# A change to a kernel

A Trainium2 kernel in Tile for eight cores. Each change is traced through the code before it is run; then its result is given, and at the end why.

## The inputs

From the reference program:

~~~python
kernel_name = 'mk_adaln_d1_jaxref_r8_90346e'
~~~

The reference program's inputs, by name, type and shape, before any split over the cores:

~~~text
L0_attn_hidden_states: bfloat16 [1, 1024, 256]
L0_attn_Wq: bfloat16 [256, 256]
L0_attn_Wk: bfloat16 [256, 64]
L0_attn_Wv: bfloat16 [256, 64]
L0_attn_Wo: bfloat16 [256, 256]
L0_ffn_gate_w: bfloat16 [60, 256]
L0_ffn_shared_gate_w: bfloat16 [1, 256]
L0_ffn_w13: bfloat16 [60, 352, 256]
L0_ffn_w2: bfloat16 [60, 256, 176]
L0_ffn_se_gate_up_w: bfloat16 [1408, 256]
L0_ffn_se_down_w: bfloat16 [256, 704]
L0_c: bfloat16 [1, 256]
L0_wmod: bfloat16 [256, 1536]
~~~

## The kernel

This version passes the check below.

~~~python
import numpy as np
import ml_dtypes
import concourse.bass as bass
from concourse import mybir
AF = mybir.ActivationFunctionType
ALU = mybir.AluOpType
AX = mybir.AxisListType
BF = mybir.dt.bfloat16
F32 = mybir.dt.float32
I32 = mybir.dt.int32
GROUPS = [list(range(8))]
CAP = 24
NV = 64
SAFE = 336400.0
def input_shard_spec():
    ranks = ("core_a", "core_b", "hbm")
    return {"L0_attn_hidden_states": (None, ranks, None)}
def _consts():
    ident = np.eye(128, dtype=np.float32)
    tri = np.triu(np.ones((128, 128), np.float32), 1)
    p = np.arange(128)
    sel = (p[:, None] == 32 * (p[None, :] // 32) + 16).astype(np.float32)
    row = (p % 32 == 16).astype(np.float32)
    return np.concatenate([ident, tri, sel[:, ::32], 1 - row[:, None], row[:, None]], axis=1).astype(ml_dtypes.bfloat16)
def _rope():
    inv = 1.0 / 10000.0 ** (np.arange(0, 8, 2, dtype=np.float32) / np.float32(8))
    f = np.arange(1024, dtype=np.float32)[:, None] * inv[None, :].astype(np.float32)
    c = np.repeat(np.cos(f), 2, axis=1)
    s = np.repeat(np.sin(f), 2, axis=1)
    s[:, 0::2] *= -1.0
    return np.concatenate([c, s], axis=1).astype(np.float32)
def kernel(tc, ins, outs):
    nc = tc.nc
    x_d = ins["L0_attn_hidden_states"]
    out_d = outs[0]
    wq_d, wk_d, wv_d, wo_d = (ins["L0_attn_W" + n] for n in "qkvo")
    gw_d, sgw_d = ins["L0_ffn_gate_w"], ins["L0_ffn_shared_gate_w"]
    w13_d, w2_d = ins["L0_ffn_w13"], ins["L0_ffn_w2"]
    seg_d, sed_d = ins["L0_ffn_se_gate_up_w"], ins["L0_ffn_se_down_w"]
    c_d, wm_d = ins["L0_c"], ins["L0_wmod"]
    pid_sp = nc.sync.partition_id()
    pid_pl = nc.gpsimd.partition_id()
    cst_d = nc.inline_tensor(_consts(), name="cst")
    rope_d = nc.inline_tensor(_rope(), name="ropetab")
    with (
        tc.sbuf_pool(name="w", bufs=1) as wp,
        tc.sbuf_pool(name="p2", bufs=3) as p2,
        tc.sbuf_pool(name="p4", bufs=4) as p4,
        tc.psum_pool(name="big", bufs=2) as pbig,
        tc.psum_pool(name="acc", bufs=2) as pacc,
        tc.psum_pool(name="tr", bufs=2) as ptr,
        tc.manual_schedule(engines={mybir.EngineType.PE, mybir.EngineType.Activation, mybir.EngineType.DVE, mybir.EngineType.Pool, mybir.EngineType.SP}),
    ):
        def T(shape, dt, name):
            return wp.tile(shape, dt, name=name)
        def BIG():
            return pbig.tile([128, 2, 512], F32, name="big", tag="big")
        def ACC():
            return pacc.tile([128, 512], F32, name="acc", tag="acc")
        def TRB():
            return ptr.tile([128, 8, 128], BF, name="trb", tag="tr")
        def TRF():
            return ptr.tile([128, 512], F32, name="trf", tag="tr")
        x = T([128, 256], BF, "x")
        cT = T([128, 2], BF, "cT")
        wm = T([128, 2, 512], BF, "wm")
        wm2 = T([128, 2, 1024], BF, "wm2")
        cst = T([128, 262], BF, "cst")
        wkv = T([128, 2, 160], BF, "wkv")
        rope = T([128, 16], F32, "rope")
        wq = T([128, 2, 384], BF, "wq")
        w13n = T([128, 8, 3, 256], BF, "w13n")
        wo = T([128, 4, 256], BF, "wo")
        wog = T([128, 4, 256], BF, "wog")
        gwn = T([128, 256], BF, "gwn")
        gwn_zero = T([128, 256], BF, "gwn_zero")
        w2n = T([128, 2, 8, 176], BF, "w2n")
        segn = T([128, 11, 256], BF, "segn")
        sedn = T([128, 2, 704], BF, "sedn")
        ident, tri = cst[:, 0:128], cst[:, 128:256]
        e0 = nc.s_assert_within(pid_sp * 8 - (pid_sp // 7) * 4, 0, 52, skip_runtime_bounds_check_because="rank is at most 7: 56 - 4")
        ex = bass.ds(e0, 8)
        wm_v = wm_d[:, :].rearrange("(k p) n -> p k n", p=128)
        nc.sync.dma_start(out=x[:], in_=x_d[0])
        nc.scalar.dma_start(out=cT[:], in_=c_d[0].rearrange("(k p) -> p k", p=128))
        nc.sync.dma_start(out=cst[:], in_=cst_d[:, :])
        nc.sync.dma_start(out=wm[:], in_=wm_v[:, :, 0:512])
        nc.sync.dma_start(out=wkv[:, :, 0:64], in_=wk_d[:, :].rearrange("(k p) n -> p k n", p=128))
        nc.sync.dma_start(out=wkv[:, :, 64:128], in_=wv_d[:, :].rearrange("(k p) n -> p k n", p=128))
        nc.sync.dma_start(out=wq[:, :, 0:256], in_=wq_d[:, :].rearrange("(k p) n -> p k n", p=128))
        nc.sync.dma_start(out=wm2[:], in_=wm_v[:, :, 512:1536])
        nc.sync.dma_start(out=rope[:], in_=rope_d[bass.ds(pid_sp * 128, 128), :])
        nc.sync.dma_start(out=w13n[:, :, 0, :], in_=w13_d[ex, 0:128, :].rearrange("e r k -> r e k"))
        nc.sync.dma_start(out=w13n[:, :, 1, :], in_=w13_d[ex, 176:304, :].rearrange("e r k -> r e k"))
        zst = T([128, 128], BF, "zst")
        zmv = T([128, 512], BF, "zmv")
        nc.vector.memset(zst[:], 0.0)
        nc.vector.memset(zmv[:], 0.0)
        wps = ACC()
        for _ in range(8):
            nc.tensor.matmul(wps[:], zst[:], zmv[:], start=True, stop=True)
        warm = T([128, 1], F32, "warm")
        nc.vector.memset(warm[:], 0.0)
        nc.scalar.activation(out=warm[:], in_=warm[:], func=AF.Exp)
        mhalf = T([128, 1], F32, "mhalf")
        nc.vector.memset(mhalf[:], -0.5)
        phalf = T([128, 1], F32, "phalf")
        nc.vector.memset(phalf[:], 0.5)
        kpad = T([128, 4, 32], BF, "kpad")
        nc.vector.memset(kpad[:, :, 31:32], 1.0)
        vmine = T([128, 4, 32], BF, "vmine")
        nc.vector.memset(vmine[:, :, 16:32], 0.0)
        nc.vector.memset(vmine[:, :, 16:17], 1.0)
        qpad = T([128, 4, 4, 32], BF, "qpad")
        nc.vector.memset(qpad[:, :, :, 31:32], 0.0)
        e70 = T([128, 1], F32, "e70")
        nc.vector.memset(e70[:], 70.0)
        ones = T([128, 32], BF, "ones")
        nc.vector.memset(ones[:], 1.0)
        kTm = T([128, 130], BF, "kTm")
        nc.vector.memset(kTm[:, 129:130], 0.0)
        nc.vector.memset(w13n[:, :, 2, :], 0.0)
        nc.gpsimd.memset(wo[:], 0.0)
        nc.gpsimd.memset(gwn_zero[:], 0.0)
        lgb = T([128, 65], F32, "lgb")
        ones32 = T([128, 128], F32, "ones32")
        nc.gpsimd.memset(lgb, 0.0)
        nc.gpsimd.memset(lgb[:, 56:60], -1e30)
        nc.gpsimd.memset(ones32[:], 1.0)
        wk_s = wkv[:, :, 0:64].rearrange("p k (g d) -> p k g d", g=4)
        wk_o = wkv[:, :, 128:160].rearrange("p k (g d) -> p k g d", g=4)
        wq_s = wq[:, :, 0:256].rearrange("p k (h d) -> p k h d", h=16)
        wq_o = wq[:, :, 256:384].rearrange("p k (h d) -> p k h d", h=16)
        identf = T([128, 128], F32, "identf")
        rowm = T([128, 6], F32, "rowm")
        ce = T([128, 2], F32, "ce")
        nc.scalar.activation(out=ce[:], in_=cT[:], func=AF.Exp, scale=-1.0)
        def layernorm_stats(src, name, mid=None):
            st = T([128, 6], F32, name + "st")
            nc.vector.bn_stats(st[:], src)
            if mid:
                mid()
            mv = T([128, 2], F32, name + "mv")
            nc.vector.bn_aggr(mv[:], st[:])
            ve = T([128, 1], F32, name + "ve")
            nc.vector.tensor_scalar(ve[:], mv[:, 1:2], 1e-5, None, op0=ALU.add)
            rstd = T([128, 1], F32, name + "rs")
            nc.gpsimd.tensor_tensor(rstd[:], ve[:], mhalf[:, 0:1], op=ALU.pow)
            return mv, rstd
        def normalize(src, mv, rstd, name):
            xn = T([128, 256], F32, name + "xn")
            nc.vector.tensor_scalar(xn[:], src, mv[:, 0:1], rstd[:], op0=ALU.subtract, op1=ALU.mult)
            return xn
        mvA, rstdA = layernorm_stats(x[:], "l1")
        nc.gpsimd.tensor_copy(identf[:], ident)
        nc.gpsimd.tensor_copy(rowm[:], cst[:, 256:262])
        for k in range(2):
            nc.gpsimd.tensor_copy(wk_o[:, k, :, 0:8:2], wk_s[:, k, :, 1:8:2])
            nc.gpsimd.tensor_copy(wk_o[:, k, :, 1:8:2], wk_s[:, k, :, 0:8:2])
        for k in range(2):
            nc.gpsimd.tensor_copy(wq_o[:, k, :, 0:8:2], wq_s[:, k, :, 1:8:2])
            nc.gpsimd.tensor_copy(wq_o[:, k, :, 1:8:2], wq_s[:, k, :, 0:8:2])
        nc.vector.tensor_scalar(ce[:], ce[:], 1.0, None, op0=ALU.add)
        cr = T([128, 2], F32, "cr")
        nc.vector.reciprocal(cr[:], ce[:])
        sc32 = T([128, 2], F32, "sc32")
        nc.vector.tensor_tensor(sc32[:], cr[:], cT[:], op=ALU.mult)
        sc = T([128, 2, 2], BF, "sc")
        nc.vector.tensor_copy(sc[:, 0, :], sc32[:])
        nc.vector.tensor_tensor(sc[:, 1, :], sc32[:], sc[:, 0, :], op=ALU.subtract)
        xnA = normalize(x[:], mvA, rstdA, "l1")
        def mod_cols(w, cols):
            ps = TRF()
            for i, c0 in enumerate(cols):
                for n in range(4):
                    nc.tensor.matmul(ps[:, i:i + 1], w[:, n % 2, c0:c0 + 128], sc[:, n // 2, n % 2:n % 2 + 1], start=(n == 0), stop=(n == 3))
            return ps
        modA = T([128, 4], F32, "modA")
        psm = mod_cols(wm, [0, 128, 256, 384])
        nc.vector.tensor_copy(modA[:, 0:2], psm[:, 0:2])
        nc.vector.tensor_scalar(modA[:, 2:4], psm[:, 2:4], 1.0, None, op0=ALU.add)
        def transpose_mod(xn, mod, name, after=None):
            hh = T([128, 2, 128], BF, name + "hi")
            h32 = T([128, 2, 128], F32, name + "f")
            hl = T([128, 2, 128], BF, name + "lo")
            pss = [TRF(), TRF()]
            for k in range(2):
                nc.tensor.transpose(pss[k][:, 0:128], xn[:, 128 * k:128 * k + 128], identf[:])
            if after:
                after()
            nc.vector.tensor_scalar(h32[:, 0, :], pss[0][:, 0:128], mod[:, 2:3], mod[:, 0:1], op0=ALU.mult, op1=ALU.add)
            nc.scalar.activation(out=h32[:, 1, :], in_=pss[1][:, 0:128], func=AF.Identity, scale=mod[:, 3:4], bias=mod[:, 1:2])
            nc.vector.tensor_copy(hh[:, 0], h32[:, 0])
            nc.vector.tensor_tensor(hl[:, 0], h32[:, 0], hh[:, 0], op=ALU.subtract)
            nc.vector.tensor_copy(hh[:, 1], h32[:, 1])
            nc.vector.tensor_tensor(hl[:, 1], h32[:, 1], hh[:, 1], op=ALU.subtract)
            return hh, hl
        hT, hTl = transpose_mod(xnA, modA, "h1")
        pkv = TRF()
        seq = [(hT, 0), (hT, 1), (hTl, 0), (hTl, 1)]
        for n, (h_, k) in enumerate(seq):
            nc.tensor.matmul(pkv[:, 0:160], h_[:, k, :], wkv[:, k, :], start=(n == 0), stop=(n == 3))
        pq = ACC()
        for n, (h_, k) in enumerate(seq):
            nc.tensor.matmul(pq[:, 0:384], h_[:, k, :], wq[:, k, :], start=(n == 0), stop=(n == 3))
        C, S_ = rope[:, 0:8], rope[:, 8:16]
        pk = pkv[:, 0:64].rearrange("p (g d) -> p g d", g=4)
        pks = pkv[:, 128:160].rearrange("p (g d) -> p g d", g=4)
        kv32 = T([128, 160], F32, "kv32")
        k32 = kv32[:, 0:64].rearrange("p (g d) -> p g d", g=4)
        k32s = kv32[:, 128:160].rearrange("p (g d) -> p g d", g=4)
        kt1 = T([128, 4, 8], F32, "kt1")
        kt2 = T([128, 4, 8], F32, "kt2")
        ksq = T([128, 4, 16], F32, "ksq")
        nc.vector.tensor_copy(kv32[:], pkv[:, 0:160])
        nc.scalar.activation(out=ksq[:], in_=k32, func=AF.Square)
        nc.scalar.copy(out=kpad[:, :, 8:16], in_=k32[:, :, 8:16])
        nc.scalar.copy(out=kpad[:, :, 24:31], in_=k32[:, :, 8:15])
        nc.vector.tensor_tensor(kt1[:], k32[:, :, 0:8], C[:, None, :].broadcast_to([128, 4, 8]), op=ALU.mult)
        nc.vector.tensor_tensor(kt2[:], k32s, S_[:, None, :].broadcast_to([128, 4, 8]), op=ALU.mult)
        nc.vector.tensor_tensor(kpad[:, :, 0:8], kt1[:], kt2[:], op=ALU.add)
        nc.vector.tensor_copy(kpad[:, :, 17:24], kpad[:, :, 1:8])
        with nc.allow_low_precision("norm bound"):
            nc.vector.tensor_reduce(kpad[:, :, 16:17], ksq[:], axis=AX.X, op=ALU.add)
        psk = TRB()
        nc.tensor.transpose(psk[:, 0, :], kpad[:].rearrange("p g d -> p (g d)"), ident)
        km1 = T([128, 1], F32, "km1")
        nc.vector.reduce_max(km1[:], psk[:, 0, :], axis=AX.X)
        nc.vector.tensor_scalar(kTm[:, 0:128], psk[:, 0, :], rowm[:, 4:5], None, op0=ALU.mult)
        nc.vector.tensor_scalar(kTm[:, 128:129], km1[:], rowm[:, 5:6], None, op0=ALU.mult)
        nc.scalar.copy(out=vmine[:, :, 0:16], in_=kv32[:, 64:128].rearrange("p (g d) -> p g d", g=4))
        kT = T([128, 8, 130], BF, "kT")
        vA = T([128, 8, 4, 32], BF, "vA")
        vAf, vmf = vA[:].rearrange("p r g d -> p r (g d)"), vmine[:].rearrange("p g d -> p (g d)")
        with tc.collective(replica_groups=GROUPS, shared_outs=[kT[:]], sems=1, stream="k") as cc:
            inc = cc.remote_dma_broadcast_einops(kT[:], kTm[:], remote_sem=cc.sems[0], repeat="R p f -> S p R f")
            cc.wait_inc(cc.sems[0], inc, acquire=[kT[:]])
        with tc.collective(replica_groups=GROUPS, shared_outs=[vAf], sems=1, stream="v") as cc:
            inc = cc.remote_dma_broadcast_einops(vAf, vmf, remote_sem=cc.sems[0], repeat="R p f -> S p R f")
            cc.wait_inc(cc.sems[0], inc, acquire=[vAf])
        q32 = T([128, 4, 4, 16], F32, "q32")
        q32h = q32[:].rearrange("p g j d -> p (g j) d")
        pq16 = pq[:, 0:256].rearrange("p (h d) -> p h d", h=16)
        pqs = pq[:, 256:384].rearrange("p (h d) -> p h d", h=16)
        qpv = qpad[:].rearrange("p j g d -> p g j d")
        qt1 = T([128, 16, 8], F32, "qt1")
        qt2 = T([128, 16, 8], F32, "qt2")
        qsq = T([128, 16, 16], F32, "qsq")
        qn2 = T([128, 16], F32, "qn2")
        qn = T([128, 16], F32, "qn")
        nc.scalar.copy(out=q32h[:, :, 8:16], in_=pq16[:, :, 8:16])
        nc.scalar.activation(out=qsq[:].rearrange("p h d -> p (h d)"), in_=pq[:, 0:256], func=AF.Square)
        nc.vector.tensor_tensor(qt1[:], pq16[:, :, 0:8], C[:, None, :].broadcast_to([128, 16, 8]), op=ALU.mult)
        nc.vector.tensor_tensor(qt2[:], pqs, S_[:, None, :].broadcast_to([128, 16, 8]), op=ALU.mult)
        nc.vector.tensor_tensor(q32h[:, :, 0:8], qt1[:], qt2[:], op=ALU.add)
        nc.scalar.copy(out=qpv[:, :, :, 0:16], in_=q32[:])
        nc.vector.tensor_reduce(qn2[:], qsq[:], axis=AX.X, op=ALU.add)
        nc.vector.tensor_single_scalar(qn[:].bitcast(I32), qn2[:].bitcast(I32), 1, op=ALU.logical_shift_right)
        nc.vector.tensor_single_scalar(qn[:].bitcast(I32), qn[:].bitcast(I32), 0x1FBD1DF5, op=ALU.add)
        kmx = T([128, 1], F32, "kmx")
        kadd = T([128, 1], F32, "kadd")
        nc.vector.reduce_max(kmx[:], kT[:, :, 128], axis=AX.X)
        nc.vector.tensor_scalar(qpv[:, :, :, 16], qn[:].rearrange("p (g j) -> p g j", g=4), -1.0663, None, op0=ALU.mult)
        nc.vector.tensor_single_scalar(kadd[:].bitcast(I32), kmx[:].bitcast(I32), 1, op=ALU.logical_shift_right)
        nc.vector.tensor_tensor(qpv[:, :, :, 17:31], q32[:, :, :, 1:15], qpv[:, :, :, 1:15], op=ALU.subtract)
        nc.vector.tensor_single_scalar(kadd[:].bitcast(I32), kadd[:].bitcast(I32), 0x1FBD1DF5, op=ALU.add)
        w13T = T([128, 8, 2, 384], BF, "w13T")
        w2A = T([128, 8, 256], BF, "w2A")
        segT = T([128, 2, 11, 128], BF, "segT")
        sedT = T([128, 6, 256], BF, "sedT")
        g32 = T([128, 2, 65], F32, "g32")
        gwm = T([128, 2, 65], F32, "gwm")
        on_act = [True]
        def evac(dst, src):
            if on_act[0]:
                nc.scalar.copy(out=dst, in_=src)
            else:
                nc.vector.tensor_copy(dst, src)
        def fill_gu(i0):
            ps = TRB()
            for i in range(2):
                for k in range(2):
                    for b in range(2):
                        nc.tensor.transpose(ps[:, 4 * i + 2 * k + b, :], w13n[:, i0 + i, b, 128 * k:128 * k + 128], ident)
            evac(w13T[:, i0:i0 + 2, :, 0:256], ps[:].rearrange("p (i k b) c -> p i k (b c)", i=2, k=2))
        def fill_rem(i0, late=False):
            ps = pbig.tile([128, 2, 8, 128], BF, name="bigb", tag="big")[:, 0] if late else TRB()
            for i in range(4):
                for k in range(2):
                    nc.tensor.transpose(ps[:, 2 * i + k, :], w13n[:, i0 + i, 2, 128 * k:128 * k + 128], ident)
            evac(w13T[:, i0:i0 + 4, :, 256:384], ps[:].rearrange("p (i k) c -> p i k c", k=2))
        def fill_w2(dst, i0, defer=False):
            r, c = (128, 0) if dst is w2A else (48, 128)
            ps = pbig.tile([128, 2, 8, 128], BF, name="bigb", tag="big")[:, 0]
            for a in range(4):
                for hh in range(2):
                    nc.tensor.transpose(ps[0:r, 2 * a + hh, :], w2n[:, hh, i0 + a, c:c + r], ident)
            if defer:
                return ps
            if dst is w2B:
                evac(w2B[16 * i0:16 * i0 + 48, :, :].rearrange("p e h -> p (e h)"), ps[0:48].rearrange("p b c -> p (b c)"))
                return
            evac(dst[0:r, i0:i0 + 4, :].rearrange("p e h -> p (e h)"), ps[0:r].rearrange("p b c -> p (b c)"))
        def fill_seg(b0, b1, late=False):
            ps = pbig.tile([128, 2, 8, 128], BF, name="bigb", tag="big")[:, 0] if late else TRB()
            n = b1 - b0
            for k in range(2):
                for b in range(b0, b1):
                    nc.tensor.transpose(ps[:, n * k + b - b0, :], segn[:, b, 128 * k:128 * k + 128], ident)
            evac(segT[:, :, b0:b1, :], ps[:, 0:2 * n, :].rearrange("p (k b) c -> p k b c", k=2))
        def fill_sed(b0, b1):
            ps = pacc.tile([128, 8, 128], BF, name="accb", tag="acc")
            for b in range(b0, b1):
                n = 128 if b < 5 else 64
                for hh in range(2):
                    nc.tensor.transpose(ps[0:n, 2 * (b - b0) + hh, :], sedn[:, hh, 128 * b:128 * b + n], ident)
            return ps
        def evac_sed(b1, ps):
            if b1 == 6:
                evac(sedT[:, 4, :], ps[:, 0:2, :].rearrange("p b c -> p (b c)"))
                evac(sedT[0:64, 5, :], ps[0:64, 2:4, :].rearrange("p b c -> p (b c)"))
            else:
                evac(sedT[:, 0:4, :].rearrange("p b h -> p (b h)"), ps[:].rearrange("p b c -> p (b c)"))
        modB = T([128, 4], F32, "modB")
        gsg = T([128, 512], F32, "gsg")
        gmg = T([128, 512], F32, "gmg")
        grc = T([128, 256], F32, "grc")
        scB = T([128, 2, 2, 128], BF, "scB")
        gab = T([128, 2, 256], F32, "gab")
        ga, gb = gab[:, 0, :], gab[:, 1, :]
        def fill_mod():
            psm2 = mod_cols(wm2, [256, 384, 512, 640])
            nc.vector.tensor_copy(modB[:, 0:2], psm2[:, 0:2])
            nc.vector.tensor_scalar(modB[:, 2:4], psm2[:, 2:4], 1.0, None, op0=ALU.add)
        gps = []
        def gate_floor(n):
            g, sg, mg = gab[:, n, :], gsg[:, 256 * n:256 * n + 256], gmg[:, 256 * n:256 * n + 256]
            nc.gpsimd.tensor_scalar(sg, g, 0.0, 2.0, op0=ALU.is_ge, op1=ALU.mult)
            nc.gpsimd.tensor_scalar(sg, sg, -1.0, None, op0=ALU.add)
            nc.gpsimd.tensor_tensor(mg, g, sg, op=ALU.mult)
            nc.gpsimd.tensor_scalar(mg, mg, 0.25, None, op0=ALU.max)
            nc.gpsimd.tensor_tensor(g, mg, sg, op=ALU.mult)
        def fill_gates(h):
            if h == 0:
                gps.append(TRF())
            ps = gps[0]
            for n in range(4):
                nc.tensor.matmul(ps[:, 256 * h:256 * h + 256], scB[:, n // 2, n % 2, :], wm2[:, n % 2, 768 * h:768 * h + 256], start=(n == 0), stop=(n == 3))
            if h == 0:
                return
            gf_ = gab[:].rearrange("p n c -> p (n c)")
            nc.vector.tensor_copy(gf_, ps[:])
            gate_floor(0)
            nc.gpsimd.tensor_tensor(wog[:], wo[:], ga[:, None, :].broadcast_to([128, 4, 256]), op=ALU.mult)
        def gate_recip(n):
            c = slice(256 + 64 * n, 320 + 64 * n)
            nc.vector.reciprocal(grc[:, 64 * n:64 * n + 64], gmg[:, c])
        gcs = T([128, 65], F32, "gcs")
        gct = T([128, 65], F32, "gct")
        sbB = T([128, 2, 128], F32, "sbB")
        def fill_gw():
            ps = TRB()
            for k in range(2):
                nc.tensor.transpose(ps[:, k, :], gwn[:, 128 * k:128 * k + 128], ident)
            nc.vector.tensor_copy(g32[:], ps[:, 0:2, 0:65])
            for k in range(2):
                nc.gpsimd.tensor_scalar(gwm[:, k, :], g32[:, k, :], modB[:, 2 + k:3 + k], None, op0=ALU.mult)
            nc.gpsimd.tensor_copy(sbB[:], modB[:, 0:2, None].broadcast_to([128, 2, 128]))
        def fill_gate_consts(n):
            ps = TRF()
            for k in range(2):
                nc.tensor.matmul(ps[:, 0:65], sbB[:, k, :] if n else ones32[:], (g32 if n else gwm)[:, k, :], start=(k == 0), stop=(k == 1))
            if n:
                nc.vector.tensor_tensor(gct[:], ps[:, 0:65], lgb, op=ALU.add)
            else:
                nc.vector.tensor_copy(gcs[:], ps[:, 0:65])
        flag = T([1, 1], I32, "flag")
        qmx = T([128, 1], F32, "qmx")
        ksm = T([128, 1], F32, "ksm")
        def fill_flag_a():
            nc.vector.reduce_max(qmx[:], qn[:], axis=AX.X)
            nc.vector.reduce_sum(ksm[:], kTm[:, 0:128], axis=AX.X)
            nc.vector.tensor_tensor(ksm[:], ksm[:], ksm[:], op=ALU.mult)
        def fill_flag_b():
            ft = T([1, 4], F32, "ft")
            ps = TRF()
            for n, v in enumerate((qmx, kadd, ksm)):
                nc.tensor.transpose(ps[0:1, 128 * n:128 * n + 128], v[:], identf[:])
            nc.vector.reduce_max(ft[:, 0:2], ps[0:1, 0:256].rearrange("p (n t) -> p n t", n=2), axis=AX.X)
            nc.vector.reduce_sum(ft[:, 2:3], ps[0:1, 256:384], axis=AX.X)
            nc.gpsimd.tensor_tensor(ft[:, 0:2], ft[:, 0:2], ft[:, 0:2], op=ALU.mult)
            nc.gpsimd.tensor_scalar(ft[:, 1:2], ft[:, 1:2], 1.48, None, op0=ALU.mult)
            nc.gpsimd.tensor_scalar(ft[:, 2:3], ft[:, 2:3], 5.3 / 16384, None, op0=ALU.mult)
            nc.gpsimd.tensor_tensor(ft[:, 1:2], ft[:, 1:2], ft[:, 2:3], op=ALU.add)
            nc.gpsimd.tensor_tensor(ft[:, 0:1], ft[:, 0:1], ft[:, 1:2], op=ALU.mult)
            nc.gpsimd.tensor_scalar(flag[:], ft[:, 0:1], SAFE, None, op0=ALU.is_gt)
        def pre_warm(n, w=512):
            for _ in range(n):
                nc.tensor.matmul(wps[:, 0:w], zst[:], zmv[:, 0:w], start=True, stop=True)
        wps = ACC()
        pre_warm(4)
        psw = TRB()
        for i in range(2):
            for k in range(2):
                for b in range(2):
                    nc.tensor.transpose(psw[:, 4 * i + 2 * k + b, :], w13n[:, i, b, 128 * k:128 * k + 128], ident)
        pre_warm(1)
        psq0 = pbig.tile([128, 2, 8, 128], BF, name="bigb", tag="big")[:, 0]
        nc.tensor.transpose(psq0[:, 0, :], qpad[:, 0].rearrange("p g d -> p (g d)"), ident)
        qT0 = T([128, 128], BF, "qT0")
        nc.scalar.copy(out=qT0[:], in_=psq0[:, 0, :])
        psq = TRB()
        for j in range(1, 4):
            nc.tensor.transpose(psq[:, j, :], qpad[:, j].rearrange("p g d -> p (g d)"), ident)
        qT = T([128, 4, 128], BF, "qT")
        on_act[0] = False
        pre_warm(1, 256)
        kTf = T([128, 8, 128], BF, "kTf")
        for hf in range(2):
            nc.vector.tensor_scalar(kTf[:, 4 * hf:4 * hf + 4], kT[:, 4 * hf:4 * hf + 4, 0:128], kadd[:], None, op0=ALU.add)
        nc.vector.tensor_copy(qT[:, 1:4], psq[:, 1:4])
        evac(w13T[:, 0:2, :, 0:256], psw[:].rearrange("p (i k b) c -> p i k (b c)", i=2, k=2))
        nc.gpsimd.tensor_scalar(gwn[:], gwn_zero[:], kadd[:], 0.0, op0=ALU.mult, op1=ALU.mult)
        nc.sync.dma_start(out=gwn[0:56, :], in_=gw_d[0:56, :])
        nc.sync.dma_start(out=gwn[60:64, :], in_=gw_d[56:60, :])
        nc.sync.dma_start(out=gwn[64:65, :], in_=sgw_d[:, :])
        wo_v = wo_d[:, :].rearrange("(g j d) n -> g d j n", g=4, j=4)
        for g in range(4):
            nc.sync.dma_start(out=wo[32 * g:32 * g + 16, :, :], in_=wo_v[g])
        nc.sync.dma_start(out=segn[:, 0:5, :], in_=seg_d[0:640, :].rearrange("(b p) k -> p b k", p=128))
        nc.sync.dma_start(out=segn[:, 5:10, :], in_=seg_d[704:1344, :].rearrange("(b p) k -> p b k", p=128))
        nc.sync.dma_start(out=segn[0:64, 10, :], in_=seg_d[640:704, :])
        nc.sync.dma_start(out=segn[64:128, 10, :], in_=seg_d[1344:1408, :])
        nc.sync.dma_start(out=w13n[0:48, :, 2, :], in_=w13_d[ex, 128:176, :].rearrange("e r k -> r e k"))
        nc.sync.dma_start(out=w13n[64:112, :, 2, :], in_=w13_d[ex, 304:352, :].rearrange("e r k -> r e k"))
        nc.sync.dma_start(out=sedn[:], in_=sed_d[:, :].rearrange("(k p) f -> p k f", p=128))
        for hh in range(2):
            nc.sync.dma_start(out=w2n[:, hh], in_=w2_d[ex, 128 * hh:128 * hh + 128, :].rearrange("e h i -> h e i"))
        hA = [T([128, 2, 256], BF, "hA%d" % p) for p in range(4)]
        hB = [T([128, 2, 192], BF, "hB%d" % p) for p in range(4)]
        w2B = T([128, 4, 256], BF, "w2B")
        iota_i = T([128, CAP * NV], I32, "iota_i")
        iota1 = T([128, CAP, NV], BF, "iota1")
        nc.gpsimd.tensor_copy(scB[:].rearrange("p n k c -> p (n k) c"), sc[:].rearrange("p n k -> p (n k)")[:, :, None].broadcast_to([128, 4, 128]))
        nc.gpsimd.iota(iota_i[:], pattern=[[1, CAP], [0, NV]], base=1, channel_multiplier=0)
        nc.gpsimd.tensor_copy(iota1[:].rearrange("p s e -> p (s e)"), iota_i[:])
        nc.gpsimd.memset(w2B[:], 0.0)
        for p in range(4):
            nc.gpsimd.memset(hA[p][:, 0, 192:256], 0.0)
            nc.gpsimd.memset(hB[p][:], 0.0)
        OT = ACC()
        pat = ACC()
        On = T([128, 4, 128], BF, "On")
        def norm_a(j):
            otc = p2.tile([128, 128], F32, name="otc", tag="otc")
            nc.vector.tensor_copy(otc[:], OT[:, 128 * j:128 * j + 128])
            return otc
        def norm_l(otc):
            ps = TRF()
            nc.tensor.matmul(ps[:, 0:4], otc[:], rowm[:, 0:4], start=True, stop=True)
            r4 = p2.tile([128, 4], F32, name="r4", tag="r4")
            h4 = p2.tile([128, 2, 4], BF, name="h4", tag="h4")
            rb = p2.tile([128, 2, 4, 32], BF, name="rb", tag="rb")
            nc.vector.tensor_scalar(r4[:], ps[:, 0:4], 1e-36, None, op0=ALU.max)
            nc.vector.reciprocal(r4[:], r4[:])
            nc.vector.tensor_copy(h4[:, 0], r4[:])
            nc.vector.tensor_tensor(h4[:, 1], r4[:], h4[:, 0], op=ALU.subtract)
            nc.vector.tensor_copy(rb[:], h4[:, :, :, None].broadcast_to([128, 2, 4, 32]))
            return rb
        def norm_b(dst, otc, rb):
            ps = TRF()
            for n in range(2):
                nc.tensor.matmul(ps[:, 0:128], rb[:, n].rearrange("p g d -> p (g d)"), ident, start=(n == 0), stop=(n == 1))
            nc.vector.tensor_tensor(dst, otc[:], ps[:, 0:128], op=ALU.mult)
        def proj(j):
            nc.tensor.matmul(px[:, 0:256], On[:, j, :], wog[:, j, :], start=(j == 0), stop=(j == 3))
        def pv(j, kh, Ps):
            for k4 in range(4):
                kt = 4 * kh + k4
                for g in range(4):
                    nc.tensor.matmul(OT[32 * g:32 * g + 32, 128 * j:128 * j + 128], vA[:, kt, g, :], Ps[g // 2][:, g % 2, 128 * k4:128 * k4 + 128],
                                     start=(kt == 0), stop=(kt == 7), tile_position=(0, 32 * g))
                if j == 3:
                    for g in range(4):
                        nc.tensor.matmul(pat[32 * g:32 * g + 32, 384:512], ones[:], Ps[g // 2][:, g % 2, 128 * k4:128 * k4 + 128],
                                         start=(kt == 0), stop=(kt == 7), tile_position=(0, 32 * g))
        def keep_warm(n):
            for _ in range(n):
                nc.tensor.matmul(pat[:, 256:512], zst[:], zmv[:, 0:256], start=True, stop=True)
        def scores(q, kh, gp):
            sps = BIG()
            for k4 in range(4):
                for a in range(2):
                    r = slice(64 * gp + 32 * a, 64 * gp + 32 * a + 32)
                    nc.tensor.matmul(sps[:, a, 128 * k4:128 * k4 + 128], kTf[r, 4 * kh + k4, :], q[r, :],
                                     start=True, stop=True, tile_position=(64 * gp + 32 * a, 0))
            P = p4.tile([128, 2, 512], BF, name="P", tag="P")
            nc.scalar.activation(out=P[:], in_=sps[:], func=AF.Exp, scale=0.25, bias=e70[:])
            return P
        nrm = {}
        Ps = {}
        def N(step, j):
            def run():
                if step == "l":
                    nrm[j] = (nrm[j], norm_l(nrm[j]))
                else:
                    norm_b(On[:, j, :], *nrm[j])
            return run
        def PV(u):
            def run():
                pv(u // 2, u % 2, Ps.pop(u))
                if u % 2 == 1 and u < 7:
                    nrm[u // 2] = norm_a(u // 2)
            return run
        F = lambda f, *a: (lambda: f(*a))
        work = [
            [],
            [F(fill_gu, 2), F(keep_warm, 1)],
            [F(fill_gu, 4), F(keep_warm, 1)],
            [PV(0), fill_mod],
            [F(fill_gu, 6)],
            [PV(1), fill_gw],
            [N("l", 0), F(fill_seg, 0, 4)],
            [PV(2), F(fill_gates, 0)],
            [F(fill_gates, 1), N("b", 0)],
            [PV(3), F(fill_gate_consts, 0), fill_flag_a],
            [N("l", 1), F(fill_seg, 4, 8)],
            [PV(4), F(fill_gate_consts, 1)],
            [N("b", 1), F(fill_rem, 0)],
            [PV(5), fill_flag_b, F(gate_floor, 1)],
            [N("l", 2)],
            [PV(6), N("b", 2)],
        ]
        for v in range(16):
            Ps.setdefault(v // 2, []).append(scores(qT[:, v // 4, :] if v >= 4 else qT0[:], v // 2 % 2, v % 2))
            for f in work[v]:
                f()
        on_act[0] = True
        fill_w2(w2B, 0)
        PV(7)()
        rl = T([128, 128], F32, "rl")
        nc.vector.reciprocal(rl[:], pat[:, 384:512])
        flag_v = nc.values_load(flag[0:1, 0:1], min_val=0, max_val=1)
        with tc.If(flag_v > 0):
            qj = T([128, 4, 32], BF, "qj")
            qTj = T([128, 128], BF, "qTj")
            mxj = T([128, 4], F32, "mxj")
            Onj = T([128, 128], BF, "Onj")
            acO = T([128, 128], F32, "acO")
            acL = T([128, 128], F32, "acL")
            kTk = T([128, 128], BF, "kTk")
            vAk = T([128, 4, 32], BF, "vAk")
            Pk = T([128, 4, 128], BF, "Pk")
            def q_transposed():
                ps = TRB()
                nc.tensor.transpose(ps[:, 0, :], qj[:].rearrange("p g d -> p (g d)"), ident)
                nc.vector.tensor_copy(qTj[:], ps[:, 0, :])
            with tc.For_i(0, 4, 1) as jv:
                nc.vector.tensor_copy(qj[:], qpad[:, bass.ds(jv, 1), :, :].rearrange("p o g d -> p (o g) d"))
                nc.vector.memset(qj[:, :, 16:17], 0.0)
                q_transposed()
                for g in range(4):
                    sps = BIG()
                    r = slice(32 * g, 32 * g + 32)
                    for hf in range(2):
                        nc.tensor.matmul(sps[:, hf, :], qTj[r, :], kTf[r, 4 * hf:4 * hf + 4, :].rearrange("p r t -> p (r t)"),
                                         start=True, stop=True, tile_position=(32 * g, 0))
                    nc.vector.reduce_max(mxj[:, g:g + 1], sps[:].rearrange("p a b -> p (a b)"), axis=AX.X)
                nc.vector.tensor_scalar(qj[:, :, 31], mxj[:], -1.0, None, op0=ALU.mult)
                q_transposed()
                nc.vector.memset(acO[:], 0.0)
                nc.vector.memset(acL[:], 0.0)
                with tc.For_i(0, 8, 1) as kv:
                    nc.vector.tensor_copy(kTk[:], kTf[:, bass.ds(kv, 1), :].rearrange("p o t -> p (o t)"))
                    nc.vector.tensor_copy(vAk[:], vA[:, bass.ds(kv, 1), :, :].rearrange("p o g d -> p (o g) d"))
                    sps = [BIG(), BIG()]
                    for g in range(4):
                        r = slice(32 * g, 32 * g + 32)
                        nc.tensor.matmul(sps[g // 2][:, g % 2, 0:128], kTk[r, :], qTj[r, :], start=True, stop=True, tile_position=(32 * g, 0))
                    for n in range(2):
                        nc.scalar.activation(out=Pk[:, 2 * n:2 * n + 2, :], in_=sps[n][:, :, 0:128], func=AF.Exp, scale=0.25, bias=e70[:])
                    for g in range(4):
                        nc.tensor.matmul(OT[32 * g:32 * g + 32, 384:512], vAk[:, g, :], Pk[:, g, :], start=True, stop=True, tile_position=(0, 32 * g))
                    for g in range(4):
                        nc.tensor.matmul(pat[32 * g:32 * g + 32, 384:512], ones[:], Pk[:, g, :], start=True, stop=True, tile_position=(0, 32 * g))
                    nc.vector.tensor_tensor(acO[:], acO[:], OT[:, 384:512], op=ALU.add)
                    nc.vector.tensor_tensor(acL[:], acL[:], pat[:, 384:512], op=ALU.add)
                nc.vector.reciprocal(rl[:], acL[:])
                nc.vector.tensor_tensor(Onj[:], acO[:], rl[:], op=ALU.mult)
                nc.vector.tensor_copy(On[:, bass.ds(jv, 1), :].rearrange("p o t -> p (o t)"), Onj[:])
            nc.vector.tensor_copy(OT[:, 384:512], acO[:])
        nc.vector.tensor_tensor(On[:, 3, :], OT[:, 384:512], rl[:], op=ALU.mult)
        px = TRF()
        for j in range(3):
            proj(j)
        w2mid = fill_w2(w2B, 4, defer=True)
        proj(3)
        nc.scalar.copy(out=w2B[64:112, :, :].rearrange("p e h -> p (e h)"), in_=w2mid[0:48].rearrange("p b c -> p (b c)"))
        w2early = fill_w2(w2A, 0, defer=True)
        x1 = T([128, 256], F32, "x1")
        wrm = ACC()
        def idle_warm(n):
            for _ in range(n):
                nc.tensor.matmul(wrm[:, 0:256], zst[:], zmv[:, 0:256], start=True, stop=True)
        nc.vector.tensor_tensor(x1[:], px[:, 0:256], x[:], op=ALU.add)
        pst = [TRF(), TRF()]
        for k in range(2):
            nc.tensor.transpose(pst[k][:, 0:128], x1[:, 128 * k:128 * k + 128], identf[:])
        x1T = T([128, 2, 128], F32, "x1T")
        for k in range(2):
            nc.scalar.copy(out=x1T[:, k], in_=pst[k][:, 0:128])
        fill_w2(w2A, 4)
        mvB, rstdB = layernorm_stats(x1[:], "l2")
        plg = TRF()
        for k in range(2):
            nc.tensor.matmul(plg[:, 0:65], x1T[:, k, :], gwm[:, k, :], start=(k == 0), stop=(k == 1))
        fill_rem(4, True)
        fill_seg(8, 11, True)
        idle_warm(3)
        nmean = T([128, 1], F32, "nmean")
        nc.vector.tensor_scalar(nmean[:], mvB[:, 0:1], -1.0, None, op0=ALU.mult)
        nc.vector.tensor_copy(w2A[:, 0:4, :].rearrange("p e h -> p (e h)"), w2early.rearrange("p b c -> p (b c)"))
        lr = T([128, 65], F32, "lr")
        lg = T([128, 65], F32, "lg")
        nc.vector.scalar_tensor_tensor(lr[:], gcs[:], nmean[:], plg[:, 0:65], op0=ALU.mult, op1=ALU.add)
        nc.vector.scalar_tensor_tensor(lg[:], lr[:], rstdB[:], gct[:], op0=ALU.mult, op1=ALU.add)
        top8 = T([128, 8], F32, "top8")
        nc.vector.max(top8[:], lg[:, 0:NV])
        mask = T([128, NV], BF, "mask")
        nc.vector.tensor_scalar(mask[:], lg[:, 0:NV], top8[:, 3:4], None, op0=ALU.is_ge)
        nm1 = T([128, 1], F32, "nm1")
        nc.gpsimd.tensor_scalar(nm1[:], top8[:, 0:1], -1.0, None, op0=ALU.mult)
        xn2 = T([128, 256], BF, "xn2")
        nc.vector.tensor_scalar(xn2[:], x1[:], mvB[:, 0:1], rstdB[:], op0=ALU.subtract, op1=ALU.mult)
        ex_ = T([128, NV], F32, "ex_")
        se = T([128, 1], F32, "se")
        sgz = T([128, 1], F32, "sgz")
        nc.scalar.activation(out=sgz[:], in_=lg[:, 64:65], func=AF.Exp, scale=-1.0)
        nc.scalar.activation(out=ex_[:], in_=lg[:, 0:NV], func=AF.Exp, bias=nm1[:], accum_out=se[:])
        ppos = TRF()
        nc.tensor.matmul(ppos[:, 0:NV], tri, mask[:], start=True, stop=True)
        psx = TRB()
        for k in range(2):
            nc.tensor.transpose(psx[:, k, :], xn2[:, 128 * k:128 * k + 128], ident)
        h2T = T([128, 2, 128], BF, "h2T")
        idle_warm(3)
        for k in range(2):
            nc.scalar.activation(out=h2T[:, k, :], in_=psx[:, k, :], func=AF.Identity, scale=modB[:, 2 + k:3 + k], bias=modB[:, k:k + 1])
        posp = T([128, NV], BF, "posp")
        nc.vector.scalar_tensor_tensor(posp[:], ppos[:, 0:NV], 1.0, mask[:], op0=ALU.add, op1=ALU.mult)
        S = T([128, CAP, NV], BF, "S")
        for hf in range(2):
            hs_ = slice(32 * hf, 32 * hf + 32)
            nc.vector.tensor_tensor(S[:, :, hs_], iota1[:, :, hs_], posp[:, None, hs_].broadcast_to([128, CAP, 32]), op=ALU.is_equal)
        rse = T([128, 1], F32, "rse")
        nc.vector.reciprocal(rse[:], se[:])
        cw = T([128, NV], BF, "cw")
        nc.vector.scalar_tensor_tensor(cw[:], ex_[:], rse[:], mask[:], op0=ALU.mult, op1=ALU.mult)
        Sw1 = T([128, 8, 2, 64], BF, "Sw1")
        Sw2 = T([128, 4, 2, 64], BF, "Sw2")
        def combine_weights(h):
            cwv = cw[:].rearrange("p (r h i) -> p h i r", h=2, i=4)[:, h, :, :, None].broadcast_to([128, 4, 8, 8])
            for b in range(3):
                src = S[:, 8 * b:8 * b + 8, :].rearrange("p s (r h i) -> p h i r s", h=2, i=4)[:, h]
                if b == 2 - 2 * h:
                    dst = Sw2[:, :, h, :]
                else:
                    dst = Sw1[:, 4 * h:4 * h + 4, b - h, :]
                nc.gpsimd.tensor_tensor(dst.rearrange("p i (r s) -> p i r s", s=8), src, cwv, op=ALU.mult)
        ov = T([128, NV], BF, "ov")
        nc.gpsimd.tensor_single_scalar(ov[:], posp[:], CAP + 0.5, op=ALU.is_gt)
        ovn = T([1, NV], I32, "ovn")
        ovt = T([1, 1], I32, "ovt")
        combine_weights(0)
        combine_weights(1)
        xs = [T([128, 8, 8 * CAP], BF, "xs%d" % k) for k in range(2)]
        xin = [T([128, 8, 8 * CAP], BF, "xin%d" % k) for k in range(2)]
        disp = tc.collective(replica_groups=GROUPS, shared_outs=[xin[0][:], xin[1][:]], sems=2, stream="d")
        cc = disp.__enter__()
        incs = []
        Sv = S[:].rearrange("p s e -> p e s")
        for k in range(2):
            for rp in range(2):
                if k == 0:
                    bg = BIG()
                    big = [bg[:, 0], bg[:, 1]]
                elif rp == 0:
                    big = [ACC()[:], ACC()[:]]
                else:
                    big = [TRF()[:], TRF()[:]]
                for n in range(2):
                    r2 = 2 * rp + n
                    nc.tensor.matmul(big[n][:, 0:16 * CAP].rearrange("p (e s) -> p e s", s=CAP), xn2[:, 128 * k:128 * k + 128], Sv[:, 16 * r2:16 * r2 + 16, :], start=True, stop=True)
                if k == 0:
                    pieces = [(bg[:, :, 0:16 * CAP].rearrange("p a (r f) -> p a r f", r=2), xs[k][:, 4 * rp:4 * rp + 4, :].rearrange("p (a r) f -> p a r f", a=2), rp)]
                else:
                    pieces = [(big[n][:, 0:16 * CAP].rearrange("p (r f) -> p r f", r=2), xs[k][:, 4 * rp + 2 * n:4 * rp + 2 * n + 2, :], n) for n in range(2)]
                for src, dst, on_scalar in pieces:
                    if not on_scalar:
                        nc.vector.tensor_scalar(dst, src, modB[:, 2 + k:3 + k], modB[:, k:k + 1], op0=ALU.mult, op1=ALU.add)
                    else:
                        nc.scalar.activation(out=dst, in_=src, func=AF.Identity, scale=modB[:, 2 + k:3 + k], bias=modB[:, k:k + 1])
            incs.append(cc.remote_dma_broadcast_einops(xin[k][:], xs[k][:], remote_sem=cc.sems[k], rearrange="R p S f -> S p R f"))
        for k in range(2):
            cc.wait_inc(cc.sems[k], incs[k], acquire=[xin[k][:]])
        disp.__exit__(None, None, None)
        nc.scalar.activation(out=warm[:], in_=se[:], func=AF.Silu)
        wrm = ACC()
        nc.vector.tensor_scalar(sgz[:], sgz[:], 1.0, None, op0=ALU.add)
        sgate = T([128, 1], F32, "sgate")
        nc.vector.reciprocal(sgate[:], sgz[:])
        gT = BIG()
        uT = BIG()
        gf = gT[:].rearrange("p a b -> p (a b)")
        uf = uT[:].rearrange("p a b -> p (a b)")
        for b in range(5):
            for k in range(2):
                nc.tensor.matmul(gf[:, 128 * b:128 * b + 128], segT[:, k, b, :], h2T[:, k, :], start=(k == 0), stop=(k == 1))
        for k in range(2):
            nc.tensor.matmul(uf[:, 640:768], segT[:, k, 10, :], h2T[:, k, :], start=(k == 0), stop=(k == 1))
        for b in range(5):
            for k in range(2):
                nc.tensor.matmul(uf[:, 128 * b:128 * b + 128], segT[:, k, 5 + b, :], h2T[:, k, :], start=(k == 0), stop=(k == 1))
        pov = uT[:, 1, 256:512]
        nc.tensor.matmul(pov[0:1, 0:NV], ones[:, 0:1], ov[:], start=True, stop=True)
        sed0 = fill_sed(0, 4)
        sed1 = fill_sed(4, 6)
        on_act[0] = False
        gate_recip(0)
        nc.vector.tensor_copy(ovn[:], pov[0:1, 0:NV])
        nc.vector.reduce_max(ovt[:], pov[0:1, 0:NV], axis=AX.X)
        evac_sed(4, sed0)
        evac_sed(6, sed1)
        on_act[0] = True
        sgs = T([128, 768], BF, "sgs")
        hs = T([128, 768], BF, "hs")
        nc.scalar.activation(out=sgs[:, 0:640], in_=gf[:, 0:640], func=AF.Silu)
        nc.scalar.activation(out=sgs[0:64, 640:768], in_=uf[0:64, 640:768], func=AF.Silu)
        nc.vector.tensor_tensor(hs[0:64, 640:768], sgs[0:64, 640:768], uf[64:128, 640:768], op=ALU.mult)
        nc.vector.tensor_tensor(hs[:, 0:640], sgs[:, 0:640], uf[:, 0:640], op=ALU.mult)
        SwTa = T([128, 8, 128], BF, "SwTa")
        SwTb = T([128, 4, 128], BF, "SwTb")
        def sw_transpose():
            ps = TRB()
            for i in range(4):
                nc.tensor.transpose(ps[:, i, :], Sw2[:, i].rearrange("p b f -> p (b f)"), ident)
            for i in range(4):
                nc.tensor.transpose(ps[:, 4 + i, :], Sw1[:, i].rearrange("p b f -> p (b f)"), ident)
            nc.scalar.copy(out=SwTa[:], in_=ps[:])
        def sw_transpose_last():
            ps = TRB()
            for i in range(4):
                nc.tensor.transpose(ps[:, i, :], Sw1[:, 4 + i].rearrange("p b f -> p (b f)"), ident)
            nc.vector.tensor_copy(SwTb[:], ps[:, 0:4])
        sw_transpose()
        NS = 8 * CAP
        oo = [T([128, n, 256], BF, "oo%d" % n_) for n_, n in enumerate((6, 3, 3))]
        rr = [T([128, n, 256], BF, "rr%d" % n_) for n_, n in enumerate((6, 3, 3))]
        piece = ((0, 0), (0, 3), (1, 0), (2, 0))
        def exp_a(p):
            if p == 0:
                g, u = ACC()[:], ACC()[:]
            else:
                gu = BIG()
                g, u = gu[:, 0], gu[:, 1]
            rem = TRF()
            for t, dst in ((0, g), (2, rem[:]), (1, u)):
                for a in range(2):
                    i = p + 4 * a
                    o = dst[:, NS * a:NS * a + NS].rearrange("p (b r s) -> p b r s", b=3, r=8)
                    for k in range(2):
                        mv = xin[k][:, :, CAP * i:CAP * i + CAP].rearrange("p r (b s) -> p b r s", b=3)
                        nc.tensor.matmul(o, w13T[:, i, k, 128 * t:128 * t + 128], mv, start=(k == 0), stop=(k == 1))
            sgA = p2.tile([128, 2 * NS], BF, name="sgA", tag="sgA")
            sgB = p2.tile([48, 2 * NS], BF, name="sgB", tag="sgB")
            nc.scalar.activation(out=sgA[:], in_=g[:, 0:2 * NS], func=AF.Silu)
            nc.scalar.activation(out=sgB[:], in_=rem[0:48, 0:2 * NS], func=AF.Silu)
            nc.vector.tensor_tensor(hA[p][:, :, 0:NS], sgA[:].rearrange("p (a c) -> p a c", a=2), u[:, 0:2 * NS].rearrange("p (a c) -> p a c", a=2), op=ALU.mult)
            for a in range(2):
                nc.vector.tensor_tensor(hB[p][64 * a:64 * a + 48, a, :], sgB[:, NS * a:NS * a + NS], rem[64:112, NS * a:NS * a + NS], op=ALU.mult)
        def exp_b(p):
            o, cb = oo[piece[p][0]], piece[p][1]
            po1 = ACC()
            po2 = ACC()
            fA, fB = hA[p][:].rearrange("p a c -> p (a c)"), hB[p][:].rearrange("p a c -> p (a c)")
            for a, c, cB in ((0, 0, 0), (1, 320, 256)):
                nc.tensor.matmul(po1[:, 256 * a:256 * a + 256], fA[:, c:c + 128], w2A[:, p + 4 * a, :], start=True, stop=False)
                nc.tensor.matmul(po1[:, 256 * a:256 * a + 256], fB[:, cB:cB + 128], w2B[:, p, :], start=False, stop=True)
            for a, c in ((0, 128), (1, 192)):
                nc.tensor.matmul(po2[:, 0:256], fA[:, c:c + 128], w2A[:, p + 4 * a, :], start=(a == 0), stop=False)
            nc.tensor.matmul(po2[:, 0:256], fB[:, 128:256], w2B[:, p, :], start=False, stop=True)
            nc.scalar.copy(out=o[:, cb:cb + 2, :].rearrange("p a f -> p (a f)"), in_=po1[:])
            nc.vector.tensor_copy(o[:, cb + 2, :], po2[:, 0:256])
        def shared_down(ps, b0, b1):
            for b in range(b0, b1):
                m = 128 if b < 5 else 64
                nc.tensor.matmul(ps[:, 0:256], hs[0:m, 128 * b:128 * b + 128], sedT[0:m, b, :], start=(b == 0), stop=(b == 5))
        def send(h):
            with tc.collective(replica_groups=GROUPS, shared_outs=[rr[h][:]], sems=1, stream="r%d" % h) as cc:
                inc = cc.remote_dma_broadcast_einops(rr[h][:], oo[h][:], remote_sem=cc.sems[0], rearrange="R (h S s) i f -> S (h R s) i f", sizes={"s": 8, "h": 2})
                cc.wait_inc(cc.sems[0], inc, acquire=[rr[h][:]])
        exp_a(0)
        gate_recip(2)
        exp_a(1)
        for p in range(4):
            if 0 < p < 3:
                exp_a(p + 1)
            exp_b(p)
            if p > 0:
                send(p - 1)
            if p == 2:
                sw_transpose_last()
                shb = BIG()
                psh = shb[:, 0]
                shared_down(psh, 0, 4)
            if p == 3:
                shared_down(psh, 4, 6)
            if p == 0:
                gate_recip(1)
            if p == 1:
                gate_recip(3)
                x1g = T([128, 256], F32, "x1g")
                nc.gpsimd.tensor_tensor(grc[:], grc[:], gsg[:, 256:512], op=ALU.mult)
                nc.gpsimd.tensor_tensor(x1g[:], x1[:], grc[:], op=ALU.mult)
        z = T([128, 256], F32, "z")
        zs = T([128, 2, 256], BF, "zs")
        nc.vector.scalar_tensor_tensor(z[:], psh[:, 0:256], sgate[:], x1g[:], op0=ALU.mult, op1=ALU.add)
        nc.scalar.copy(out=zs[:, 0], in_=z[:])
        nc.vector.tensor_tensor(zs[:, 1], z[:], zs[:, 0], op=ALU.subtract)
        pc = ACC()
        def term(p, b):
            w = (SwTa[:, 4 + p, :], SwTb[:, p, :], SwTa[:, p, :])[b]
            return w, rr[piece[p][0]][:, piece[p][1] + b, :]
        terms = [term(p, b) for b in (2, 0, 1) for p in range(3)] + [(ident, zs[:, 0])] + [term(3, b) for b in (2, 0, 1)] + [(ident, zs[:, 1])]
        for n, (w, m) in enumerate(terms):
            nc.tensor.matmul(pc[:, 0:256], w, m, start=(n == 0), stop=(n == len(terms) - 1))
        ovt_v = nc.values_load(ovt[0:1, 0:1], min_val=0, max_val=128)
        with tc.If(ovt_v > 0):
            cwo = T([128, NV], F32, "cwo")
            nc.vector.tensor_tensor(cwo[:], cw[:], ov[:], op=ALU.mult)
            wb = T([128, 3, 256], BF, "wb")
            w2b_ = T([128, 2, 176], BF, "w2b_")
            wbT = T([128, 2, 384], BF, "wbT")
            w2bT = T([128, 2, 256], BF, "w2bT")
            sgo = T([128, 256], BF, "sgo")
            ho = T([128, 256], BF, "ho")
            yt = T([128, 256], F32, "yt")
            cwe = T([128, 1], F32, "cwe")
            nc.vector.memset(wb[:, 2, :], 0.0)
            with tc.For_i(0, NV, 1) as v:
                cnt = nc.values_load(ovn[0:1, bass.ds(v, 1)], min_val=0, max_val=128)
                with tc.If(cnt > 0):
                    e = nc.s_assert_within(v - (v // 60) * 4, 0, 59, skip_runtime_bounds_check_because="v is below 64: 63 - 4")
                    one = bass.ds(e, 1)
                    for dst, r0, n in ((wb[:, 0, :], 0, 128), (wb[:, 1, :], 176, 128), (wb[0:48, 2, :], 128, 48), (wb[64:112, 2, :], 304, 48)):
                        nc.sync.dma_start(out=dst, in_=w13_d[one, r0:r0 + n, :].rearrange("e r k -> (e r) k"))
                    nc.sync.dma_start(out=w2b_[:], in_=w2_d[one, :, :].rearrange("e (hh p) i -> p (e hh) i", p=128))
                    ps = TRB()
                    for k in range(2):
                        for b in range(3):
                            nc.tensor.transpose(ps[:, 3 * k + b, :], wb[:, b, 128 * k:128 * k + 128], ident)
                    nc.vector.tensor_copy(wbT[:].rearrange("p k c -> p (k c)"), ps[:, 0:6, :].rearrange("p b c -> p (b c)"))
                    ps = TRB()
                    for hh in range(2):
                        nc.tensor.transpose(ps[:, hh, :], w2b_[:, hh, 0:128], ident)
                        nc.tensor.transpose(ps[0:48, 2 + hh, :], w2b_[:, hh, 128:176], ident)
                    nc.vector.tensor_copy(w2bT[:, 0, :], ps[:, 0:2, :].rearrange("p b c -> p (b c)"))
                    nc.vector.tensor_copy(w2bT[0:48, 1, :], ps[0:48, 2:4, :].rearrange("p b c -> p (b c)"))
                    gu = BIG()
                    for t, o in ((0, gu[:, 0, 0:128]), (2, gu[:, 0, 128:256]), (1, gu[:, 1, 0:128])):
                        for k in range(2):
                            nc.tensor.matmul(o, wbT[:, k, 128 * t:128 * t + 128], h2T[:, k, :], start=(k == 0), stop=(k == 1))
                    nc.scalar.activation(out=sgo[:], in_=gu[:, 0, 0:256], func=AF.Silu)
                    nc.vector.tensor_tensor(ho[:, 0:128], sgo[:, 0:128], gu[:, 1, 0:128], op=ALU.mult)
                    nc.vector.tensor_tensor(ho[0:48, 128:256], sgo[0:48, 128:256], gu[64:112, 0, 128:256], op=ALU.mult)
                    po = ACC()
                    nc.tensor.matmul(po[:, 0:256], ho[:, 0:128], w2bT[:, 0, :], start=True, stop=False)
                    nc.tensor.matmul(po[:, 0:256], ho[0:48, 128:256], w2bT[0:48, 1, :], start=False, stop=True)
                    nc.vector.tensor_copy(cwe[:], cwo[:, bass.ds(v, 1)])
                    nc.vector.tensor_scalar(yt[:], po[:, 0:256], cwe[:], None, op0=ALU.mult)
                    nc.vector.tensor_tensor(pc[:, 0:256], pc[:, 0:256], yt[:], op=ALU.add)
        yo = T([128, 256], BF, "yo")
        nc.vector.tensor_tensor(yo[:], pc[:, 0:256], gb, op=ALU.mult)
        every = T([128, 8, 256], BF, "every")
        hv = [slice(0, 64), slice(64, 128)]
        with tc.collective(replica_groups=GROUPS, shared_outs=[every[:]], sems=2, stream="o") as cc:
            incs = [cc.remote_dma_broadcast_einops(every[h], yo[h], remote_sem=cc.sems[n], repeat="R p f -> S p R f") for n, h in enumerate(hv)]
            for n, h in enumerate(hv):
                cc.wait_inc(cc.sems[n], incs[n], acquire=[every[h]])
        for h in hv:
            nc.scalar.dma_start(out=out_d[0].rearrange("(r p) f -> p r f", p=128)[h], in_=every[h])
~~~

## The check

Each version is built for the chip and then run in the instruction-level simulator with its race detector on. The run must end, and the outputs must be finite and agree with the reference within bounds. A version can fail by a data race, a semaphore race, a deadlock, NaN or inf, wrong values, a read of memory that it has not written, or a refusal by the build. The simulator fills memory that was never written with NaN and refuses most reads of bytes that still belong to an earlier tile. Tile gives a tile its slot at its first write; tiles of one tag take their slots in the order in which the code first writes them, while other ready work may be reordered; a deadlock over slots is found when the kernel is built.

## Change 1, to the kernel above

~~~diff
--- before.py
+++ after.py
@@ -535,9 +535,14 @@
             Ps.setdefault(v // 2, []).append(scores(qT[:, v // 4, :] if v >= 4 else qT0[:], v // 2 % 2, v % 2))
             for f in work[v]:
                 f()
+        fill_w2(w2B, 0)
         on_act[0] = True
-        fill_w2(w2B, 0)
         PV(7)()
+        px = TRF()
+        for j in range(3):
+            proj(j)
+        w2mid = fill_w2(w2B, 4, defer=True)
+        nc.scalar.copy(out=w2B[64:112, :, :].rearrange("p e h -> p (e h)"), in_=w2mid[0:48].rearrange("p b c -> p (b c)"))
         rl = T([128, 128], F32, "rl")
         nc.vector.reciprocal(rl[:], pat[:, 384:512])
         flag_v = nc.values_load(flag[0:1, 0:1], min_val=0, max_val=1)
@@ -589,13 +594,10 @@
                 nc.vector.tensor_tensor(Onj[:], acO[:], rl[:], op=ALU.mult)
                 nc.vector.tensor_copy(On[:, bass.ds(jv, 1), :].rearrange("p o t -> p (o t)"), Onj[:])
             nc.vector.tensor_copy(OT[:, 384:512], acO[:])
+            for j in range(3):
+                proj(j)
         nc.vector.tensor_tensor(On[:, 3, :], OT[:, 384:512], rl[:], op=ALU.mult)
-        px = TRF()
-        for j in range(3):
-            proj(j)
-        w2mid = fill_w2(w2B, 4, defer=True)
         proj(3)
-        nc.scalar.copy(out=w2B[64:112, :, :].rearrange("p e h -> p (e h)"), in_=w2mid[0:48].rearrange("p b c -> p (b c)"))
         w2early = fill_w2(w2A, 0, defer=True)
         x1 = T([128, 256], F32, "x1")
         wrm = ACC()
~~~

### Trace

1. Hunk by hunk.
 - Hunk 1 moves `fill_w2(w2B, 0)` ahead of `on_act[0] = True`. It then adds, after `PV(7)()`, `px = TRF()`, `proj(0..2)`, `w2mid = fill_w2(w2B, 4, defer=True)` and the ScalarE copy into `w2B[64:112]`. Tags touched: "big" and "tr".
 - Hunk 2 adds `proj(0..2)` inside `tc.If(flag_v > 0)` after the loop, and removes the old `px`, projections, `w2mid` and copy from after the If. `proj(3)` stays after `On[:, 3, :]`.

2. `fill_w2(w2B, 0)` under `on_act[0] == False`. `dst is w2B`, so r, c = 48, 128, and `evac(w2B[0:48], ps[0:48])` now runs as VectorE `tensor_copy`, bf16 PSUM to SBUF. Both operands start at partition 0, a shape of 48 x 1024. VectorE reads PSUM of any dtype. Legal, and `w2B` was zeroed by gpsimd before it.

3. The second copy writes `w2B[64:112]` from `w2mid[0:48]`: the same line as before, only earlier. `16 * i0` with i0=4 would be 64 as well. Its bytes are read later by `exp_b`. Closed.

4. Slots of "big" (bufs 2). Writes run: scores v=14, v=15, `fill_w2(w2B,0)`, `w2mid`. Scores tiles are released by the Exp activations; the w2B tile by the VectorE copy. `w2mid` takes the slot of scores 15, whose Exp is on ScalarE before anything that waits on it. In the If, `BIG()` needs slots: both earlier tiles have their readers already issued before the If. That is easier than the old order. Afterwards `w2early` is deferred, as before, and its reader is a VectorE copy after `fill_w2(w2A, 4)`; two big tiles are live there, then `fill_rem(4, True)` takes the third. Its transposes wait for a slot, at the latest until w2early's copy, which on VectorE follows `layernorm_stats` and `nmean`. Those do not depend on `fill_rem`. The sequence is unchanged by the diff.

5. Slots of "tr" (bufs 2). `px` is now first written before the If and held until the `x1` add after it. Inside the If, `q_transposed` calls `TRB()` twice per trip; each is released by `tensor_copy(qTj)`. With `px` in one slot, one remains: every `TRB` waits only for its previous copy. Does the loop need two at once? The first `ps` is dead after its copy, before the second call. No cycle. After the If, `pst = [TRF(), TRF()]` needs two: one slot free, the other after the `x1` add reads `px`. The transposes need `x1` anyway.

6. Readers of `On[:, 0..2]`. Who has written them before the early `proj`? `N("b", 0)` at v=8, `N("b", 1)` at v=12, `N("b", 2)` at v=15. All precede. `wog` comes from `fill_gates(1)` at v=8. So the first group is fed.

7. Accumulation in `px`: `proj(j)` has `start=(j == 0)`, `stop=(j == 3)`. Normal path: j=0 clears and overwrites, j=1, 2 add, then `proj(3)` adds. Does anything else clear that bank between? The PSUM page of the Trainium skill says a first matmul clears the whole 2 KiB bank on the quadrants written. `px` is alone in its tr bank while live; `w2mid` transposes are in a big bank, OT and pat in acc banks. So the partial sum survives.

8. Flag path: the loop rewrites `On[:, jv]` for jv 0 to 3 through VectorE. The added `proj(0)` inside the If restarts with `start=True`, clearing and overwriting all 256 columns, then 1 and 2 add the repaired values. After it, `On[:, 3]` is made from OT and `rl`, and `proj(3)` adds. Correct value on the chip either way. Is the group left open across the If a build refusal? `stop` has no hardware effect by the same page, and no printed line checks it.

9. Ordering hazards: loop writes of `On` against earlier projection reads, and the second `proj` against the first, fall to tracked On and px tiles; both projections are on PE. `rl` reads `pat[:, 384:512]` after PV(7), while `fill_flag_b` has long been issued. `values_load(flag)` is unaffected.

10. VectorE queue: the w2B evacuation precedes `rl`, and waits on PE transposes issued before PV(7); PE transposes wait for scores-14 Exp. `norm_b(2)` on VectorE comes earlier and waits for its PE matmul, issued earlier. ScalarE copy of `w2mid` waits for PE work after `proj(2)`, needing `N("b",2)`. No backward edge.

11. Weighing: the riskiest access is the projection group opened before the If. `start=(j == 0)` in the repeated `proj` gives the flag path the right sum on the chip, and the lone bank closes the normal one. A tr slot held across the If is met by sequential release. The forecast is a pass, with residual doubt over a tile live through the control-flow block.

Verdict before the run: it passes the check (chance of passing: 83 in 100).

### Result

The version deadlocked.

~~~text
concourse.bass_interp.DeadlockException: Deadlock detected!
Tile trb_987 (needed by I-973, BassTileLoopBlock from kernel.py::563) is waiting for a slot of tag 'tr' of pool 'tr' (bufs=2); only 1 of that tag's slots is held (by trf_933), but this control-flow block can't start until as many are free as its body uses.
If the tiles on a line above must be live at the same time, raise bufs= for their tag or give some of them another tag.
Core 0 deadlocked waiting for tile slot trb_987 (space=PSUM, bytes=262144, tag=Some("tr_tr_114")) in instruction I-973
Core 0, ins I-1047, InstTensorCopy from kernel.py::596 deadlocked waiting for instruction I-1034, InstMatmult from kernel.py::588 to complete in instruction I-1047
Core 0, ins I-1047, InstTensorCopy from kernel.py::596 deadlocked waiting for instruction I-1042, InstTensorTensor from kernel.py::591 to complete in instruction I-1047
Core 0, ins I-1047, InstTensorCopy from kernel.py::596 deadlocked waiting for instruction I-1037, InstMatmult from kernel.py::588 to complete in instruction I-1047
Core 0, ins I-1047, InstTensorCopy from kernel.py::596 deadlocked waiting for instruction I-1010, InstMemset from kernel.py::576 to complete in instruction I-1047
Core 0, ins I-1047, InstTensorCopy from kernel.py::596 deadlocked waiting for instruction I-973, BassTileLoopBlock from kernel.py::563 to start in instruction I-1047
Core 0, ins I-1048, InstMatmult from kernel.py::476 deadlocked waiting for instruction I-1046, InstTensorCopy from kernel.py::595 to complete in instruction I-1048
Core 0, ins I-1048, InstMatmult from kernel.py::476 deadlocked waiting for instruction I-973, BassTileLoopBlock from kernel.py::563 to start in instruction I-1048
~~~

## Trying a fix

The message says that the loop block I-973 from line 563, `tc.For_i(0, 4, 1)`, cannot start: its tile `trb_987` lacks a slot of tag "tr" (bufs=2) while `trf_933` holds the other. `trf_933` is `px`, which the change now writes before the If and which lives until the `x1` add after it. The loop body calls `q_transposed()` twice, and each call makes its own `TRB()`, so the block reserves two slots before entry; only one is free. Step 5 counted live tiles one at a time inside the body. The waits of I-1047 and I-1048 follow from the unstarted loop. One repair is to make the body need one "tr" slot. The two transposes are never needed together, so one tile per trip serves both. The eight PSUM banks are all allotted, so a third buffer has no room. The overflow loop's two `TRB()` tiles come after `px` has been read.

~~~diff
--- before.py
+++ after.py
@@ -557,6 +557,5 @@
             vAk = T([128, 4, 32], BF, "vAk")
             Pk = T([128, 4, 128], BF, "Pk")
-            def q_transposed():
-                ps = TRB()
+            def q_transposed(ps):
                 nc.tensor.transpose(ps[:, 0, :], qj[:].rearrange("p g d -> p (g d)"), ident)
                 nc.vector.tensor_copy(qTj[:], ps[:, 0, :])
@@ -564,5 +563,6 @@
                 nc.vector.tensor_copy(qj[:], qpad[:, bass.ds(jv, 1), :, :].rearrange("p o g d -> p (o g) d"))
                 nc.vector.memset(qj[:, :, 16:17], 0.0)
-                q_transposed()
+                psj = TRB()
+                q_transposed(psj)
                 for g in range(4):
                     sps = BIG()
@@ -573,5 +573,5 @@
                     nc.vector.reduce_max(mxj[:, g:g + 1], sps[:].rearrange("p a b -> p (a b)"), axis=AX.X)
                 nc.vector.tensor_scalar(qj[:, :, 31], mxj[:], -1.0, None, op0=ALU.mult)
-                q_transposed()
+                q_transposed(psj)
                 nc.vector.memset(acO[:], 0.0)
                 nc.vector.memset(acL[:], 0.0)
~~~

The loop body then uses one "tr" tile, and with `px` held one of two slots is free, so the block can start. The second transpose overwrites `psj` only after the first copy into `qTj`, a tracked dependence. "big" still has both slots free once the w2B and `w2mid` copies finish, and "acc" is not allocated in the loop. The remaining risk is a hidden fault in the projection group that stays open across the If; it looks small. Chance of passing: 86 in 100.

The patched version passed the check.

The pass confirms that one "tr" tile per trip lets the loop block start while `px` is held; it does not show whether the If ran, and the patched version was not run on a chip. The patch cures the fault and keeps every move of the change. It gives up no overlap: the second transpose already depended on the first copy through `qTj`, the scores and `mxj`. No other printed place needs mending for the "tr" slots.

## Why change 1 failed

The rule that decides comes from the message: a control-flow block "can't start until as many are free as its body uses". The slot cannot come back first, because the last reader of `px`, the `x1` add, lies behind the block. Before the change `px = TRF()` stood after the If, so no projection tile held a "tr" slot when the loop began.

On a chip. The build stops while the instructions are being ordered, so no program exists and nothing reaches a chip.

The trace in hindsight. Step 5 went wrong: "with `px` in one slot, one remains: every `TRB` waits only for its previous copy", closed with "No cycle". It assumed without checking that the block needs only its peak of simultaneous tiles. Two slots, one of them held, and two `TRB()` tiles per trip were all countable before the run. The patched version confirms the count, since it changes only the number of tiles in the body.

Step 10's "No backward edge" leaves out the loop's wait for its slots. Step 11's "met by sequential release" repeats the error of step 5.

Step 4's "easier than the old order" is also unsupported: `w2mid` now takes its "big" slot before the If, where formerly only `fill_w2(w2B, 0)` did so after the last scores. Both have copies before the If, so no fault follows. Steps 6 and 7 on the accumulation stand.

To carry over. When a change makes a pool tile live across a Tile `If` or loop whose body does not use it, add the slots it holds to the slots of the same tag that the body uses, and compare with `bufs`. Two `TRB()` tiles freed one after another within the body still count as two slots here. The count cannot exceed `bufs`: the same loop makes six "big" tiles in its code and runs with the two slots of that tag.
